# A change to a kernel

A Trainium2 kernel in Tile for eight cores. Each change is traced through the code before it is run; then its result is given, and at the end why.

## The inputs

From the reference program:

~~~python
kernel_name = 'mk_recurrent_d1_jaxref_r2_9564ea'
_drawn_inputs = setup_float32
def setup_float32(seed: int=0):
    np.random.seed(seed)
    _w = jnp.asarray
    def _L0_attn_setup():
        import jax, jax.numpy as jnp
        import numpy as np
        D_MODEL = 1024
        N_HEADS = 16
        HEAD_DIM = D_MODEL // N_HEADS
        SCALE = HEAD_DIM ** (-0.5)
        key = jax.random.key(0)
        ks = jax.random.split(key, 9)
        B, L, D = (4, 2048, D_MODEL)
        s = 1.0 / np.sqrt(D)
        inp = {'x': jax.random.normal(ks[0], (B, L, D), dtype=jnp.float32)}
        inp['Wq'] = jax.random.normal(ks[1], (D, D), dtype=jnp.float32) * s
        inp['bq'] = jnp.zeros((D,), dtype=jnp.float32)
        inp['Wk'] = jax.random.normal(ks[2], (D, D), dtype=jnp.float32) * s
        inp['bk'] = jnp.zeros((D,), dtype=jnp.float32)
        inp['Wv'] = jax.random.normal(ks[3], (D, D), dtype=jnp.float32) * s
        inp['bv'] = jnp.zeros((D,), dtype=jnp.float32)
        inp['Wo'] = jax.random.normal(ks[4], (D, D), dtype=jnp.float32) * s
        inp['bo'] = jnp.zeros((D,), dtype=jnp.float32)
        return inp
    _L0_attn_in = _L0_attn_setup()
    def _L0_ffn_setup():
        import jax, jax.numpy as jnp
        import numpy as np
        E = 8
        K = 2
        CAP = 256
        H = 1024
        F = 4096
        key = jax.random.key(0)
        ks = jax.random.split(key, 6)
        inp = {'hidden_states': jax.random.normal(ks[0], (2, 512, H), jnp.float32), 'router_w': jax.random.normal(ks[1], (E, H), jnp.float32) * (0.01 / np.sqrt(H)), 'w1': jax.random.normal(ks[2], (F, H), jnp.float32) * (1.0 / np.sqrt(H)), 'b1': jax.random.normal(ks[3], (F,), jnp.float32) * 0.01, 'w2': jax.random.normal(ks[4], (H, F), jnp.float32) * (1.0 / np.sqrt(F)), 'b2': jax.random.normal(ks[5], (H,), jnp.float32) * 0.01}
        return inp
    _L0_ffn_in = _L0_ffn_setup()
    _d = {'L0_attn_x': _L0_attn_in['x'], 'L0_attn_Wq': _L0_attn_in['Wq'], 'L0_attn_bq': _L0_attn_in['bq'], 'L0_attn_Wk': _L0_attn_in['Wk'], 'L0_attn_bk': _L0_attn_in['bk'], 'L0_attn_Wv': _L0_attn_in['Wv'], 'L0_attn_bv': _L0_attn_in['bv'], 'L0_attn_Wo': _L0_attn_in['Wo'], 'L0_attn_bo': _L0_attn_in['bo'], 'L0_ffn_router_w': _L0_ffn_in['router_w'], 'L0_ffn_w1': _L0_ffn_in['w1'], 'L0_ffn_b1': _L0_ffn_in['b1'], 'L0_ffn_w2': _L0_ffn_in['w2'], 'L0_ffn_b2': _L0_ffn_in['b2']}
    _x0 = _d['L0_attn_x']
    _d['L0_attn_x'] = jax.random.normal(jax.random.fold_in(jax.random.key(0), 1), (4, 1024, 1024), dtype=_x0.dtype)
    del _x0
    return _d
def setup_float32(seed=0):
    import zlib
    import numpy as np
    out = dict(_drawn_inputs(seed))
    spreads = {'L0_attn_bq': (0.0, 0.432),
     'L0_attn_bk': (0.0, 0.333),
     'L0_attn_bv': (0.0, 0.1),
     'L0_attn_bo': (0.0, 2.0)}
    factors = {'L0_ffn_b1': 8.0, 'L0_ffn_b2': 8.0}
    for name, (base, spread) in spreads.items():
        noise = np.random.default_rng([zlib.crc32(name.encode()), seed]).standard_normal(out[name].shape)
        drawn = base * np.exp(spread * noise) if base else spread * noise
        out[name] = jnp.asarray(drawn.astype(out[name].dtype))
    for name, factor in factors.items():
        out[name] = (out[name] * factor).astype(out[name].dtype)
    return out
def setup_inputs():
    return {k: jnp.asarray(v).astype(jnp.bfloat16) for k, v in setup_float32(0).items()}
~~~

## The kernel

This version passes the check below.

~~~python
import contextlib
import concourse.bass as bass
from concourse import mybir
from concourse.masks import make_identity, make_upper_triangular
ACT = mybir.ActivationFunctionType
ALU = mybir.AluOpType
AX = mybir.AxisListType
BF = mybir.dt.bfloat16
F32 = mybir.dt.float32
U32 = mybir.dt.uint32
I32 = mybir.dt.int32
ALL8 = ("core_a", "core_b", "hbm")
GROUPS = [list(range(8))]
NB = 4
D = 1024
CAP = 256.0
NT = 32
NQ = 4
NG = 2
H = 512
def input_shard_spec():
    return {
        "L0_attn_Wq": (ALL8, None),
        "L0_attn_Wk": (ALL8, None),
        "L0_attn_Wv": (ALL8, None),
        "L0_attn_Wo": ("hbm", None),
        "L0_attn_bq": (ALL8,),
        "L0_attn_bk": (ALL8,),
        "L0_attn_bv": (ALL8,),
        "L0_attn_bo": ("hbm",),
        "L0_ffn_w1": (ALL8, None),
        "L0_ffn_b1": (ALL8,),
        "L0_ffn_w2": (None, ALL8),
        "L0_ffn_b2": ("hbm",),
    }
def kernel(tc, ins, outs):
    nc = tc.nc
    out = outs[0]
    x = ins["L0_attn_x"]
    xrows = x[:, :, :].rearrange("b l d -> (b l) d")
    xhalf = x[:, :, :].rearrange("b l (h d) -> (b l h) d", h=2)
    orows = out[:, :, :].rearrange("b l d -> (b l) d")
    pid_s = nc.sync.partition_id()
    pid_v = nc.vector.partition_id()
    kvd = nc.dram_tensor("kvd", [NB * D, 128], BF)
    TT = nc.vector.tensor_tensor
    TS = nc.vector.tensor_scalar
    STT = nc.vector.scalar_tensor_tensor
    COPY = nc.vector.tensor_copy
    MM = nc.tensor.matmul
    def after(inst, dep):
        tc.add_manual_dep(inst.ins, dep.ins.name, mybir.DependencyInfo(
            mybir.DependencyClass.Sync, mybir.DependencyReason.DATA), reason="pace")
        return inst
    with (
        tc.sbuf_pool(name="const", bufs=1) as cp,
        tc.sbuf_pool(name="big", bufs=1) as bp,
        tc.sbuf_pool(name="work", bufs=2) as wp,
        tc.psum_pool(name="ps", bufs=2) as pp,
        contextlib.ExitStack() as early,
        contextlib.ExitStack() as late,
        tc.manual_schedule(engines={mybir.EngineType.PE}),
    ):
        ep = early.enter_context(tc.sbuf_pool(name="early", bufs=1))
        rwn = ep.tile([8, D], BF, name="rwn")
        nc.scalar.dma_start(out=rwn[:], in_=ins["L0_ffn_router_w"][:, :])
        wnat = {n: ep.tile([128, D], BF, name="n_" + n) for n in ("Wk", "Wv", "Wq")}
        nc.scalar.dma_start(out=wnat["Wk"][:], in_=ins["L0_attn_Wk"][:, :])
        xs = ep.tile([128, NB, D], BF, name="xs")
        for b in range(NB):
            nc.sync.dma_start(out=xs[:, b, :], in_=x[b, bass.ds(pid_s * 128, 128), :])
        nc.sync.dma_start(out=wnat["Wv"][:], in_=ins["L0_attn_Wv"][:, :])
        bias_b = cp.tile([128, 7], BF, name="bias_b")
        for i, n in enumerate(("bq", "bk", "bv")):
            nc.sync.dma_start(out=bias_b[:, i:i + 1], in_=ins["L0_attn_" + n][:].rearrange("(p o) -> p o", o=1))
        nc.sync.dma_start(
            out=bias_b[:, 3:7], in_=ins["L0_ffn_b1"][:].rearrange("(t p) -> p t", p=128),
            allow_slow_non_contiguous=True)
        w1n = ep.tile([128, 4, D], BF, name="w1n")
        w2n = ep.tile([128, 8, 512], BF, name="w2n")
        won = ep.tile([128, 4, D], BF, name="won")
        bob = cp.tile([128, H], BF, name="bob")
        b2b = cp.tile([128, H], BF, name="b2b")
        ident = cp.tile([128, 128], BF, name="ident")
        make_identity(nc, ident[:])
        ones = cp.tile([128, 128], BF, name="ones")
        nc.vector.memset(ones[:], 1.0)
        triu = cp.tile([128, 128], BF, name="triu")
        make_upper_triangular(nc, triu[:])
        trim = cp.tile([128, 128], BF, name="trim")
        nc.gpsimd.tensor_tensor(out=trim[:], in0=triu[:], in1=ones[:], op=ALU.subtract)
        iota = cp.tile([128, 128], BF, name="iota")
        nc.gpsimd.iota(iota[:], [[1, 128]], base=0, channel_multiplier=0, allow_small_or_imprecise_dtypes=True)
        iota8 = cp.tile([128, 8], F32, name="iota8")
        nc.gpsimd.iota(iota8[:], [[1, 8]], base=0, channel_multiplier=0, allow_small_or_imprecise_dtypes=True)
        iotp = cp.tile([128, 1], F32, name="iotp")
        nc.gpsimd.iota(iotp[:], [[0, 1]], base=0, channel_multiplier=1, allow_small_or_imprecise_dtypes=True)
        iott = cp.tile([128, NT], F32, name="iott")
        nc.gpsimd.iota(iott[:], [[1, NT]], base=0, channel_multiplier=0, allow_small_or_imprecise_dtypes=True)
        iotL = cp.tile([128, 4, 16], BF, name="iotL")
        nc.gpsimd.iota(iotL[:], [[0, 4], [1, 16]], base=1, channel_multiplier=0, allow_small_or_imprecise_dtypes=True)
        iotc = cp.tile([128, 4, 2], F32, name="iotc")
        nc.gpsimd.iota(iotc[:], [[0, 4], [1, 2]], base=0, channel_multiplier=0, allow_small_or_imprecise_dtypes=True)
        mhalf = cp.tile([128, 1], F32, name="mhalf")
        nc.vector.memset(mhalf[:], -0.5)
        onesf = cp.tile([128, H], BF, name="onesf")
        nc.vector.memset(onesf[:], 1.0)
        segm = ep.tile([128, 16, NT], BF, name="segm")
        nc.gpsimd.memset(segm[:], 1.0)
        nc.gpsimd.memset(segm[:, :, 0:1], 0.0)
        def blocks(ap, n=8):
            return [ap[:, k * 128:(k + 1) * 128] for k in range(n)]
        def transpose8(dst, srcs, eng):
            ps = pp.tile([128, 8, 128], BF, name="tps", bufs=2)
            for j, s in enumerate(srcs):
                nc.tensor.transpose(ps[:, j, :], s, ident[:])
            if eng == "A":
                return nc.scalar.copy(dst, ps[:, 0:len(srcs), :])
            return COPY(out=dst, in_=ps[:, 0:len(srcs), :])
        def ln_stats(xt, stat, rstd):
            st6 = wp.tile([128, 2, 6], F32, name="st6")
            for h in range(2):
                nc.vector.bn_stats(out=st6[:, h, :], in_=xt[:, h * 512:(h + 1) * 512])
            nc.vector.bn_aggr(out=stat, in_=st6[:])
            TS(out=rstd, in0=stat[:, 1:2], scalar1=1e-5, scalar2=None, op0=ALU.add)
            nc.gpsimd.tensor_tensor(out=rstd, in0=rstd, in1=mhalf[:], op=ALU.pow)
        def ln_apply(xt, stat, rstd):
            xn = wp.tile([128, D], BF, name="xn")
            TS(out=xn[:], in0=xt, scalar1=stat[:, 0:1], scalar2=rstd, op0=ALU.subtract, op1=ALU.mult)
            return xn
        def exchange(dst, src, stream, **kw):
            with tc.collective(replica_groups=GROUPS, shared_outs=[dst], shared_ins=[],
                               sems=1, stream=stream) as cc:
                (recv,) = cc.sems
                inc = cc.remote_dma_broadcast_einops(dst, src, remote_sem=recv, **kw)
                return cc.wait_inc(recv, inc, acquire=[dst], acquire_for_writing=[])
        stat = ep.tile([128, NB, 2], F32, name="stat")
        rstd = ep.tile([128, NB], F32, name="rstd")
        lps = pp.tile([128, NB + 1, 8], F32, name="sm", bufs=1)
        rT = {}
        xnb = {}
        xT = {}
        def raw_T(b, eng):
            rT[b] = ep.tile([128, 8, 128], BF, name="rT", bufs=2)
            transpose8(rT[b][:], blocks(xs[:, b, :]), eng)
        def logits(b):
            for k in range(8):
                MM(lps[:, b, :], lhsT=rT[b][:, k, :], rhs=rwT[:, k, :], start=(k == 0), stop=(k == 7))
        def normalize(b):
            xnb[b] = ln_apply(xs[:, b, :], stat[:, b, :], rstd[:, b:b + 1])
        def send_x(b, eng):
            xo = wp.tile([128, 8, 128], BF, name="xo", bufs=2)
            ev = transpose8(xo[:], blocks(xnb[b]), eng)
            xT[b] = bp.tile([128, 8, 8, 128], BF, name=f"xT{b}", tag="xT", bufs=4)
            exchange(xT[b][:], xo[:], "x", repeat="R p k t -> S p R k t")
            return ev
        ln_stats(xs[:, 0, :], stat[:, 0, :], rstd[:, 0:1])
        normalize(0)
        rwT = ep.tile([128, 8, 8], BF, name="rwT")
        rps = pp.tile([128, 8, 8], BF, name="tps", bufs=2)
        for k in range(8):
            nc.tensor.transpose(rps[:, k, :], rwn[:, k * 128:(k + 1) * 128], ident[:8, :8])
        nc.scalar.copy(rwT[:], rps[:])
        raw_T(0, "A")
        for k in range(8):
            MM(lps[:, NB, :], lhsT=ones[:], rhs=rwT[:, k, :], start=(k == 0), stop=(k == 7))
        send_x(0, "V")
        ln_stats(xs[:, 1, :], stat[:, 1, :], rstd[:, 1:2])
        raw_T(1, "A")
        logits(0)
        ln_stats(xs[:, 2, :], stat[:, 2, :], rstd[:, 2:3])
        raw_T(2, "A")
        logits(1)
        ln_stats(xs[:, 3, :], stat[:, 3, :], rstd[:, 3:4])
        raw_T(3, "A")
        logits(2)
        logits(3)
        lraw = ep.tile([128, NB + 1, 8], F32, name="lraw")
        COPY(out=lraw[:], in_=lps[:])
        lg = ep.tile([128, NB, 8], F32, name="lg")
        top = ep.tile([128, NB, 8], F32, name="top")
        idx = ep.tile([128, NB, 8], U32, name="idx")
        pay = ep.tile([128, NB, 4], F32, name="pay")
        ex4 = ep.tile([128, NB, 8], F32, name="ex4")
        se = ep.tile([128, NB], F32, name="se")
        TT(out=lg[:], in0=lraw[:, NB:NB + 1, :].to_broadcast([128, NB, 8]),
           in1=stat[:, :, 0:1].to_broadcast([128, NB, 8]), op=ALU.mult)
        TT(out=lg[:], in0=lraw[:, 0:NB, :], in1=lg[:], op=ALU.subtract)
        TT(out=lg[:], in0=lg[:], in1=rstd[:].unsqueeze(2).to_broadcast([128, NB, 8]), op=ALU.mult)
        for b in range(NB):
            nc.vector.max(out=top[:, b, :], in_=lg[:, b, :])
        TT(out=ex4[:], in0=top[:], in1=top[:, :, 0:1].to_broadcast([128, NB, 8]), op=ALU.subtract)
        nc.scalar.activation(ex4[:], ex4[:], ACT.Exp)
        for b in range(NB):
            nc.vector.max_index(out=idx[:, b, :], in_max=top[:, b, :], in_values=lg[:, b, :])
        COPY(out=pay[:, :, 0:2], in_=idx[:, :, 0:2])
        nc.vector.tensor_reduce(out=se[:], in_=ex4[:], axis=AX.X, op=ALU.add)
        nc.vector.reciprocal(out=se[:], in_=se[:])
        TT(out=pay[:, :, 2:4], in0=ex4[:, :, 0:2], in1=se[:].unsqueeze(2).to_broadcast([128, NB, 2]), op=ALU.mult)
        pall = ep.tile([128, 8, NB, 4], F32, name="pall")
        exchange(pall[:], pay[:], "r", repeat="R p b v -> S p R b v")
        wT = {}
        def make_wT(n, eng):
            wT[n] = cp.tile([128, 8, 128], BF, name="T_" + n)
            return transpose8(wT[n][:], blocks(wnat[n]), eng)
        make_wT("Wk", "A")
        make_wT("Wv", "A")
        bias = cp.tile([128, 7], F32, name="bias")
        COPY(out=bias[:], in_=bias_b[:])
        normalize(1)
        send_x(1, "V")
        carry = cp.tile([128, NB], F32, name="carry")
        phk = {}
        kvs = {}
        def proj(w, xt, half):
            ps = pp.tile([128, 512], F32, name="mm", bufs=3)
            for k in range(8):
                MM(ps[:], lhsT=wT[w][:, k, :], rhs=xt[:, half * 4:half * 4 + 4, k, :],
                   start=(k == 0), stop=(k == 7))
            return ps
        def phi(ps, col):
            ex = wp.tile([128, 512], BF, name="phe")
            nc.scalar.activation(ex[:], ps[:], ACT.Exp, bias=bias[:, col:col + 1])
            re = wp.tile([128, 512], BF, name="phr")
            act = nc.scalar.activation(re[:], ps[:], ACT.Relu, bias=bias[:, col:col + 1])
            ph = wp.tile([128, 512], BF, name="ph")
            STT(out=ph[:], in0=ex[:], scalar=1.0, in1=re[:], op0=ALU.min, op1=ALU.add)
            return ph, act
        def k_half(b, half):
            phk[b, half], act = phi(proj("Wk", xT[b], half), 1)
            return act
        def v_half(b, half):
            psv = proj("Wv", xT[b], half)
            kv = wp.tile([128, H], F32, name="kv")
            STT(out=kv[:], in0=psv[:], scalar=bias[:, 2:3], in1=phk[b, half][:], op0=ALU.add, op1=ALU.mult,
                accum_out=carry[:, b:b + 1] if half == 0 else None)
            kvs[b, half] = wp.tile([128, H], BF, name="kvs")
            return nc.vector.tensor_tensor_scan(
                out=kvs[b, half][:], data0=onesf[:], data1=kv[:],
                initial=(0.0 if half == 0 else carry[:, b:b + 1]), op0=ALU.mult, op1=ALU.add)
        def kv_store(b, half):
            ps = pp.tile([128, 4, 128], BF, name="kps", bufs=1)
            for j in range(4):
                nc.tensor.transpose(ps[:, j, :], kvs[b, half][:, j * 128:(j + 1) * 128], ident[:])
            kvt = wp.tile([128, 4, 128], BF, name="kvt")
            nc.scalar.copy(kvt[:], ps[:])
            r0 = b * D + half * H
            nc.sync.dma_start(out=kvd[r0:r0 + H, :].rearrange("(j p) c -> p j c", p=128), in_=kvt[:])
        a00 = k_half(0, 0)
        for ft in range(4):
            after(nc.sync.dma_start(out=w1n[:, ft, :], in_=ins["L0_ffn_w1"][ft * 128:(ft + 1) * 128, :]), a00)
        after(nc.sync.dma_start(out=wnat["Wq"][:], in_=ins["L0_attn_Wq"][:, :]), a00)
        pe = ep.tile([128, 4, NT], F32, name="pe")
        COPY(out=pe[:].rearrange("p v (b r) -> p v b r", r=8), in_=pall[:].rearrange("p r b v -> p v b r"))
        oh = ep.tile([128, 16, NT], BF, name="oh")
        for j in range(2):
            TT(out=oh[:, j * 8:(j + 1) * 8, :], in0=iota8[:].unsqueeze(2).to_broadcast([128, 8, NT]),
               in1=pe[:, j, :].unsqueeze(1).to_broadcast([128, 8, NT]), op=ALU.is_equal)
        run = ep.tile([128, 16, NT], BF, name="run")
        nc.vector.tensor_tensor_scan(
            out=run[:].rearrange("p a t -> p (a t)"), data0=segm[:].rearrange("p a t -> p (a t)"),
            data1=oh[:].rearrange("p a t -> p (a t)"), initial=0.0, op0=ALU.mult, op1=ALU.add)
        v_half(0, 0)
        pos = pp.tile([128, 16, NT], F32, name="sm", bufs=1)
        MM(pos[:], lhsT=trim[:], rhs=oh[:], start=True, stop=False)
        MM(pos[:], lhsT=ones[:], rhs=run[:], start=False, stop=False)
        MM(pos[:, 8:16, :], lhsT=ones[:], rhs=run[:, 0:8, NT - 1:NT].to_broadcast([128, 8, NT]),
           start=False, stop=True)
        kp = ep.tile([128, 16, NT], BF, name="kp")
        STT(out=kp[:], in0=pos[:], scalar=CAP, in1=oh[:], op0=ALU.is_le, op1=ALU.mult)
        kj = ep.tile([128, 2, NT], F32, name="kj")
        nc.vector.tensor_reduce(
            out=kj[:], in_=kp[:].rearrange("p (j e) t -> p j t e", j=2), axis=AX.X, op=ALU.add)
        kept = ep.tile([128, NT], BF, name="kept")
        TT(out=kept[:], in0=kj[:, 0, :], in1=kj[:, 1, :], op=ALU.max)
        krun = ep.tile([128, NT], BF, name="krun")
        nc.vector.tensor_tensor_scan(
            out=krun[:], data0=onesf[:, :NT], data1=kept[:], initial=0.0, op0=ALU.mult, op1=ALU.add)
        k_half(0, 1)
        kv_store(0, 0)
        pk = pp.tile([128, 2, NT], F32, name="sm", bufs=1)
        MM(pk[:, 0, :], lhsT=trim[:], rhs=kept[:], start=True, stop=False)
        MM(pk[:, 0, :], lhsT=ones[:], rhs=krun[:], start=False, stop=True)
        MM(pk[:, 1, :], lhsT=ones[:], rhs=kept[:], start=True, stop=True)
        si = ep.tile([128, 3, NT], I32, name="si")
        STT(out=si[:, 0, :], in0=pk[:, 0, :], scalar=127.0, in1=kept[:], op0=ALU.add, op1=ALU.mult)
        TS(out=si[:, 1, :], in0=si[:, 0, :], scalar1=127, scalar2=None, op0=ALU.bitwise_and)
        TS(out=si[:, 2, :], in0=si[:, 0, :], scalar1=7, scalar2=None, op0=ALU.arith_shift_right)
        def mine(ap):
            return ap.rearrange("p (b r) -> p b r", r=8)[:, :, bass.ds(pid_v, 1)]
        hif = ep.tile([128, NB, 1], F32, name="hif")
        COPY(out=hif[:], in_=mine(si[:, 1, :]))
        lof = ep.tile([128, NB, 1], F32, name="lof")
        COPY(out=lof[:], in_=mine(si[:, 2, :]))
        til = ep.tile([128, NB, 1], F32, name="til")
        TS(out=til[:], in0=mine(iott[:]), scalar1=1.0, scalar2=None, op0=ALU.add)
        pj = ep.tile([128, 2, NT], F32, name="pj")
        TT(out=pj[:], in0=kj[:], in1=pe[:, 2:4, :], op=ALU.mult)
        ptok = ep.tile([128, NB, 1], F32, name="ptok")
        TT(out=ptok[:], in0=mine(pj[:, 0, :]), in1=mine(pj[:, 1, :]), op=ALU.add)
        rhsB = ep.tile([128, NB, 3, 16], BF, name="rhsB")
        ohl = ep.tile([128, NB, 16], BF, name="ohl")
        TT(out=ohl[:], in0=iotL[:], in1=lof[:].to_broadcast([128, NB, 16]), op=ALU.is_equal)
        TS(out=rhsB[:, :, 0, :], in0=ohl[:], scalar1=iotp[:, 0:1], scalar2=None, op0=ALU.mult)
        TT(out=rhsB[:, :, 1, :], in0=ohl[:], in1=til[:].to_broadcast([128, NB, 16]), op=ALU.mult)
        TT(out=rhsB[:, :, 2, :], in0=ohl[:], in1=ptok[:].to_broadcast([128, NB, 16]), op=ALU.mult)
        ohh = ep.tile([128, NB, 128], BF, name="ohh")
        for b in range(NB):
            TS(out=ohh[:, b, :], in0=iota[:], scalar1=hif[:, b, 0:1], scalar2=None, op0=ALU.is_equal)
        v_half(0, 1)
        pl = pp.tile([128, 48], F32, name="sm", bufs=1)
        for b in range(NB):
            MM(pl[:], lhsT=ohh[:, b, :], rhs=rhsB[:, b, :, :], start=(b == 0), stop=(b == NB - 1))
        slo = ep.tile([128, 48], BF, name="slo")
        COPY(out=slo[:], in_=pl[:])
        sla = ep.tile([128, 8, 48], BF, name="sla")
        exchange(sla[:], slo[:], "r", repeat="R p v -> S p R v")
        k_half(1, 0)
        kv_store(0, 1)
        sl = ep.tile([128, 3, 16], F32, name="sl")
        nc.vector.tensor_reduce(out=sl[:].rearrange("p v s -> p (v s)"),
                                in_=sla[:].rearrange("p r v -> p v r"), axis=AX.X, op=ALU.add)
        tokf = ep.tile([128, 16], F32, name="tokf")
        STT(out=tokf[:], in0=sl[:, 1, :], scalar=128.0, in1=sl[:, 0, :], op0=ALU.mult, op1=ALU.add)
        tokc = ep.tile([128, 16], F32, name="tokc")
        TS(out=tokc[:], in0=tokf[:], scalar1=-128.0, scalar2=0.0, op0=ALU.add, op1=ALU.max)
        own = ep.tile([128, NG, 1], U32, name="own")
        COPY(out=own[:], in_=tokc[:].rearrange("p (g r) -> p g r", g=NG)[:, :, bass.ds(pid_v, 1)])
        xg = [ep.tile([128, D], BF, name=f"xg{g}") for g in range(NG)]
        gat = []
        for g in range(NG):
            gat.append(nc.gpsimd.indirect_dma_start(
                out=xg[g][:], out_offset=None, in_=xrows,
                in_offset=bass.IndirectOffsetOnAxis(ap=own[:, g, :], axis=0)))
        ix2 = ep.tile([128, 16, 2], F32, name="ix2")
        STT(out=ix2[:], in0=tokc[:].unsqueeze(2).to_broadcast([128, 16, 2]), scalar=2.0,
            in1=iotc[:, 0:1, :].to_broadcast([128, 16, 2]), op0=ALU.mult, op1=ALU.add)
        own2 = cp.tile([128, NQ, 1], U32, name="own2")
        COPY(out=own2[:], in_=ix2[:].rearrange("p (q j) c -> p q (j c)", q=NQ)[:, :, bass.ds(pid_v, 1)])
        hp2 = ep.tile([128, 16, 2], F32, name="hp2")
        TS(out=hp2[:], in0=sl[:, 2, :].unsqueeze(2).to_broadcast([128, 16, 2]),
           scalar1=0.5, scalar2=None, op0=ALU.mult)
        hp = cp.tile([128, NQ, 1], F32, name="hp")
        COPY(out=hp[:], in_=hp2[:].rearrange("p (q j) c -> p q (j c)", q=NQ)[:, :, bass.ds(pid_v, 1)])
        tok = cp.tile([128, 16], U32, name="tok")
        COPY(out=tok[:], in_=tokc[:])
        toks = cp.tile([128, 16], U32, name="toks")
        tk2 = ep.tile([128, 16], F32, name="tk2")
        TS(out=tk2[:], in0=sl[:, 1, :], scalar1=0.5, scalar2=32768.0, op0=ALU.is_lt, op1=ALU.mult)
        STT(out=toks[:], in0=tokf[:], scalar=-128.0, in1=tk2[:], op0=ALU.add, op1=ALU.add)
        fl = ep.tile([128, 2, NT], F32, name="fl")
        STT(out=fl[:, 0, :], in0=pk[:, 1, :], scalar=0.0, in1=iott[:], op0=ALU.is_gt, op1=ALU.mult)
        TS(out=fl[:, 1, :], in0=pk[:, 1, :], scalar1=128.0, scalar2=64.0, op0=ALU.is_ge, op1=ALU.mult)
        TT(out=fl[:, 1, :], in0=fl[:, 1, :], in1=iott[:], op=ALU.add)
        flm = ep.tile([128, 2], F32, name="flm")
        nc.vector.tensor_reduce(out=flm[:, 0:1], in_=fl[:, 0, :], axis=AX.X, op=ALU.max)
        nc.vector.tensor_reduce(out=flm[:, 1:2], in_=fl[:, 1, :], axis=AX.X, op=ALU.min)
        fli = cp.tile([128, 2], I32, name="fli")
        COPY(out=fli[:], in_=flm[:])
        normalize(2)
        send_x(2, "V")
        v_half(1, 0)
        k_half(1, 1)
        kv_store(1, 0)
        gstat = cp.tile([128, NG, 2], F32, name="gstat")
        grstd = cp.tile([128, NG], F32, name="grstd")
        gT = []
        def send_g(g):
            ln_stats(xg[g][:], gstat[:, g, :], grstd[:, g:g + 1])
            xn = ln_apply(xg[g][:], gstat[:, g, :], grstd[:, g:g + 1])
            xo = wp.tile([128, 8, 128], BF, name="xo", bufs=2)
            ev = transpose8(xo[:], blocks(xn), "V")
            gT.append(bp.tile([128, 8, 8, 128], BF, name=f"gT{g}", tag="xT", bufs=4))
            exchange(gT[g][:], xo[:], "x", repeat="R p k t -> S p R k t")
            return ev
        v_half(1, 1)
        send_g(0)
        kv_store(1, 1)
        make_wT("Wq", "A")
        k_half(2, 0)
        w1T = cp.tile([128, 4, 8, 128], BF, name="w1T")
        ev = send_g(1)
        after(nc.sync.dma_start(out=w2n[:], in_=ins["L0_ffn_w2"][:, :].rearrange("(t p) f -> p t f", p=128)), ev)
        v_half(2, 0)
        for ft in range(4):
            ev = transpose8(w1T[:, ft, :, :], blocks(w1n[:, ft, :]), "AV"[ft % 2])
        after(nc.sync.dma_start(out=won[:], in_=ins["L0_attn_Wo"][:, :].rearrange("(t p) d -> p t d", p=128)), ev)
        after(nc.sync.dma_start(out=bob[:], in_=ins["L0_attn_bo"][:].partition_broadcast(128)), ev)
        after(nc.sync.dma_start(out=b2b[:], in_=ins["L0_ffn_b2"][:].partition_broadcast(128)), ev)
        normalize(3)
        send_x(3, "V")
        kv_store(2, 0)
        last = nc.values_load(fli[0:1, 0:1], min_val=0, max_val=NT - 1,
                              skip_runtime_bounds_check_because="a tile index from a max over 0..31")
        def kv_half(b, half):
            k_half(b, half)
            v_half(b, half)
            kv_store(b, half)
        with tc.If(last >= 20):
            kv_half(2, 1)
            with tc.If(last >= 24):
                kv_half(3, 0)
                with tc.If(last >= 28):
                    kv_half(3, 1)
        first = nc.sync.value_load(fli[0:1, 1:2], min_val=0, max_val=127)
        copies = iter(range(NT))
        def copy_tile(dep):
            t = next(copies, None)
            if t is not None:
                after(nc.sync.dma_start(
                    out=orows[t * 128:(t + 1) * 128, :], in_=xrows[t * 128:(t + 1) * 128, :], cond=(first <= t)), dep)
        w2T = cp.tile([128, 4, D], BF, name="w2T")
        for hh in range(4):
            ps = pp.tile([128, 4, 2, 128], BF, name="tps", bufs=2)
            for ft in range(4):
                for j in range(2):
                    nc.tensor.transpose(ps[:, ft, j, :], w2n[:, 2 * hh + j, ft * 128:(ft + 1) * 128], ident[:])
            o = w2T[:, :, hh * 256:(hh + 1) * 256]
            if hh % 2:
                COPY(out=o, in_=ps[:].rearrange("p f j h -> p f (j h)"))
            else:
                nc.scalar.copy(o, ps[:].rearrange("p f j h -> p f (j h)"))
        woT = cp.tile([128, 8, H], BF, name="woT")
        for et in range(4):
            transpose8(woT[:, :, et * 128:(et + 1) * 128], blocks(won[:, et, :]), "AV"[et % 2])
        early.close()
        lp = late.enter_context(tc.sbuf_pool(name="late", bufs=1, reuse_waits="tile"))
        xf = [lp.tile([128, H], BF, name=f"xf{q}") for q in range(NQ)]
        kvg, pq, ctr, hT, s2 = {}, {}, {}, {}, {}
        def gather_kv(g):
            kvg[g] = lp.tile([128, 8, 128], BF, name="kvg", bufs=2)
            for r in range(8):
                nc.gpsimd.indirect_dma_start(
                    out=kvg[g][:, r, :], out_offset=None, in_=kvd[:, :],
                    in_offset=bass.IndirectOffsetOnAxis(ap=tok[:, g * 8 + r:g * 8 + r + 1], axis=0))
        def gather_x(q):
            nc.gpsimd.indirect_dma_start(
                out=xf[q][:], out_offset=None, in_=xhalf,
                in_offset=bass.IndirectOffsetOnAxis(ap=own2[:, q, :], axis=0))
        def q_proj(g):
            pq[g] = [phi(proj("Wq", gT[g], half), 0)[0] for half in range(2)]
        def context(g):
            kps = pp.tile([128, 8, 128], BF, name="tps", bufs=2)
            for r in range(8):
                nc.tensor.transpose(kps[:, r, :], kvg[g][:, r, :], ident[:])
            ctx = lp.tile([128, 4, 2, 2, 128], BF, name="ctx")
            for half in range(2):
                STT(out=ctx[:, :, 0, half, :], in0=kps[:, half * 4:half * 4 + 4, :], scalar=0.125,
                    in1=pq[g][half][:].rearrange("p (r t) -> p r t", t=128), op0=ALU.mult, op1=ALU.mult)
            nc.gpsimd.tensor_copy(out=ctx[:, :, 1, :, :], in_=ctx[:, :, 0, :, :])
            ctr[g] = lp.tile([128, 8, 2, 128], BF, name="ctr", bufs=2)
            exchange(ctr[g][:], ctx[:].rearrange("p j c h t -> p (j c) h t"), "c",
                     rearrange="R p S h t -> S p R h t")
        def ffn1(q):
            hT[q] = lp.tile([128, 4, H], BF, name="hT", bufs=2)
            for ft in range(4):
                ps = pp.tile([128, 512], F32, name="mm", bufs=3)
                for k in range(8):
                    MM(ps[:], lhsT=w1T[:, ft, k, :], rhs=gT[q // 2][:, (q % 2) * 4:(q % 2) * 4 + 4, k, :],
                       start=(k == 0), stop=(k == 7))
                act = nc.scalar.activation(hT[q][:, ft, :], ps[:], ACT.Gelu, bias=bias[:, 3 + ft:4 + ft])
                copy_tile(act)
        def ffn2(q):
            yt = lp.tile([128, 4, 2, H], BF, name="yt", bufs=2)
            for j in range(4):
                for c in range(2):
                    ps = pp.tile([128, 512], F32, name="mm", bufs=3)
                    for ft in range(4):
                        MM(ps[:], lhsT=hT[q][:, ft, j * 128:(j + 1) * 128], rhs=w2T[:, ft, c * H:c * H + H],
                           start=(ft == 0), stop=(ft == 3))
                    if c:
                        ev = COPY(out=yt[:, j, c, :], in_=ps[:])
                    else:
                        ev = nc.scalar.copy(yt[:, j, c, :], ps[:])
                    copy_tile(ev)
            yr = lp.tile([128, 8, H], BF, name="yr", bufs=2)
            exchange(yr[:], yt[:].rearrange("p j c e -> p (j c) e"), "y", rearrange="R p S e -> S p R e")
            return yr
        def out_proj(q):
            sps = pp.tile([128, H], F32, name="sps", bufs=1)
            for r in range(8):
                MM(sps[:], lhsT=ctr[q // 2][:, r, q % 2, :], rhs=woT[:, r, :], start=(r == 0), stop=(r == 7))
            s2[q] = lp.tile([128, H], F32, name="s2", bufs=2)
            TT(out=s2[q][:], in0=sps[:], in1=bob[:], op=ALU.add)
        def finish(q, yr):
            TT(out=yr[:, 0:4, :], in0=yr[:, 0:4, :], in1=yr[:, 4:8, :], op=ALU.add)
            TT(out=yr[:, 0:2, :], in0=yr[:, 0:2, :], in1=yr[:, 2:4, :], op=ALU.add)
            f = lp.tile([128, H], F32, name="f")
            TT(out=f[:], in0=yr[:, 0, :], in1=yr[:, 1, :], op=ALU.add)
            TT(out=f[:], in0=f[:], in1=b2b[:], op=ALU.add)
            th = lp.tile([128, H], F32, name="th")
            nc.scalar.activation(th[:], f[:], ACT.Tanh, scale=hp[:, q, 0:1])
            STT(out=f[:], in0=th[:], scalar=1.0, in1=f[:], op0=ALU.add, op1=ALU.mult)
            STT(out=f[:], in0=f[:], scalar=hp[:, q, 0:1], in1=s2[q][:], op0=ALU.mult, op1=ALU.mult)
            res = lp.tile([128, H], BF, name="res", bufs=2)
            TT(out=res[:], in0=f[:], in1=xf[q][:], op=ALU.add)
            og = lp.tile([128, 8, H], BF, name="og", bufs=2)
            exchange(og[:], res[:], "o", repeat="R p e -> S p R e")
            return og
        def scatter(q, og):
            for j in range(4):
                sc = nc.gpsimd.indirect_dma_start(
                    out=orows, out_offset=bass.IndirectOffsetOnAxis(
                        ap=toks[:, q * 4 + j:q * 4 + j + 1], axis=0),
                    in_=og[:, 2 * j:2 * j + 2, :].rearrange("p c e -> p (c e)"), in_offset=None,
                    bounds_check=NB * D - 1, oob_is_err=False)
                tc.declare_no_dep(sc.ins, group="scatter", reason="distinct rows")
                tc.add_to_no_dep_group("scatter", sc.ins)
        q_proj(0)
        gather_kv(0)
        ffn1(0)
        context(0)
        gather_x(0)
        gather_x(1)
        y0 = ffn2(0)
        q_proj(1)
        gather_kv(1)
        ffn1(1)
        context(1)
        out_proj(0)
        gather_x(2)
        gather_x(3)
        o0 = finish(0, y0)
        y1 = ffn2(1)
        out_proj(1)
        ffn1(2)
        scatter(0, o0)
        o1 = finish(1, y1)
        out_proj(2)
        y2 = ffn2(2)
        scatter(1, o1)
        ffn1(3)
        out_proj(3)
        o2 = finish(2, y2)
        y3 = ffn2(3)
        scatter(2, o2)
        o3 = finish(3, y3)
        scatter(3, o3)
~~~

## The check

Each version is built for the chip and then run in the instruction-level simulator with its race detector on. The run must end, and the outputs must be finite and agree with the reference within bounds. A version can fail by a data race, a semaphore race, a deadlock, NaN or inf, wrong values, a read of memory that it has not written, or a refusal by the build. The simulator fills memory that was never written with NaN and refuses most reads of bytes that still belong to an earlier tile. Tile gives a tile its slot at its first write; tiles of one tag take their slots in the order in which the code first writes them, while other ready work may be reordered; a deadlock over slots is found when the kernel is built.

## Change 1, to the kernel above

~~~diff
--- before.py
+++ after.py
@@ -59,7 +59,8 @@
         tc.psum_pool(name="ps", bufs=2) as pp,
         contextlib.ExitStack() as early,
         contextlib.ExitStack() as late,
-        tc.manual_schedule(engines={mybir.EngineType.PE}),
+        tc.manual_schedule(engines={mybir.EngineType.PE, mybir.EngineType.DVE,
+                                    mybir.EngineType.Activation, mybir.EngineType.Pool}),
     ):
         ep = early.enter_context(tc.sbuf_pool(name="early", bufs=1))
         rwn = ep.tile([8, D], BF, name="rwn")
@@ -117,10 +118,15 @@
             if eng == "A":
                 return nc.scalar.copy(dst, ps[:, 0:len(srcs), :])
             return COPY(out=dst, in_=ps[:, 0:len(srcs), :])
-        def ln_stats(xt, stat, rstd):
-            st6 = wp.tile([128, 2, 6], F32, name="st6")
-            for h in range(2):
-                nc.vector.bn_stats(out=st6[:, h, :], in_=xt[:, h * 512:(h + 1) * 512])
+        def ln_part(xt, h, st6=None):
+            if st6 is None:
+                st6 = wp.tile([128, 2, 6], F32, name="st6")
+            nc.vector.bn_stats(out=st6[:, h, :], in_=xt[:, h * 512:(h + 1) * 512])
+            return st6
+        def ln_stats(xt, stat, rstd, st6=None):
+            if st6 is None:
+                st6 = ln_part(xt, 0)
+            ln_part(xt, 1, st6)
             nc.vector.bn_aggr(out=stat, in_=st6[:])
             TS(out=rstd, in0=stat[:, 1:2], scalar1=1e-5, scalar2=None, op0=ALU.add)
             nc.gpsimd.tensor_tensor(out=rstd, in0=rstd, in1=mhalf[:], op=ALU.pow)
@@ -155,7 +161,9 @@
             exchange(xT[b][:], xo[:], "x", repeat="R p k t -> S p R k t")
             return ev
         ln_stats(xs[:, 0, :], stat[:, 0, :], rstd[:, 0:1])
+        part = ln_part(xs[:, 1, :], 0)
         normalize(0)
+        ln_stats(xs[:, 1, :], stat[:, 1, :], rstd[:, 1:2], part)
         rwT = ep.tile([128, 8, 8], BF, name="rwT")
         rps = pp.tile([128, 8, 8], BF, name="tps", bufs=2)
         for k in range(8):
@@ -165,7 +173,6 @@
         for k in range(8):
             MM(lps[:, NB, :], lhsT=ones[:], rhs=rwT[:, k, :], start=(k == 0), stop=(k == 7))
         send_x(0, "V")
-        ln_stats(xs[:, 1, :], stat[:, 1, :], rstd[:, 1:2])
         raw_T(1, "A")
         logits(0)
         ln_stats(xs[:, 2, :], stat[:, 2, :], rstd[:, 2:3])
@@ -365,21 +372,23 @@
         gstat = cp.tile([128, NG, 2], F32, name="gstat")
         grstd = cp.tile([128, NG], F32, name="grstd")
         gT = []
-        def send_g(g):
+        def norm_g(g):
             ln_stats(xg[g][:], gstat[:, g, :], grstd[:, g:g + 1])
-            xn = ln_apply(xg[g][:], gstat[:, g, :], grstd[:, g:g + 1])
+            return ln_apply(xg[g][:], gstat[:, g, :], grstd[:, g:g + 1])
+        def send_g(g, xn):
             xo = wp.tile([128, 8, 128], BF, name="xo", bufs=2)
             ev = transpose8(xo[:], blocks(xn), "V")
             gT.append(bp.tile([128, 8, 8, 128], BF, name=f"gT{g}", tag="xT", bufs=4))
             exchange(gT[g][:], xo[:], "x", repeat="R p k t -> S p R k t")
             return ev
+        xn = norm_g(0)
         v_half(1, 1)
-        send_g(0)
+        send_g(0, xn)
         kv_store(1, 1)
         make_wT("Wq", "A")
         k_half(2, 0)
         w1T = cp.tile([128, 4, 8, 128], BF, name="w1T")
-        ev = send_g(1)
+        ev = send_g(1, norm_g(1))
         after(nc.sync.dma_start(out=w2n[:], in_=ins["L0_ffn_w2"][:, :].rearrange("(t p) f -> p t f", p=128)), ev)
         v_half(2, 0)
         for ft in range(4):
~~~

### Trace

1. The diff, hunk by hunk.
 - Hunk 1: `tc.manual_schedule(engines=...)` grows from PE alone to PE, DVE, Activation and Pool. It touches no buffer, but it alters the instruction order of three more engines.
 - Hunk 2: `ln_stats` is split into `ln_part(xt, h, st6=None)` and `ln_stats(..., st6=None)`. Tag "st6", pool `work`, 2 slots.
 - Hunks 3 and 4: the first half of the x1 statistics comes before `normalize(0)` and the rest after it; the old call after `send_x(0, "V")` goes. Touches `xs[:, 1, :]`, `stat[:, 1, :]`, `rstd[:, 1:2]`.
 - Hunk 5: `send_g` is split. `norm_g(0)` is placed before `v_half(1, 1)`, and `norm_g(1)` is evaluated at the `send_g(1, ...)` call. Tags "st6", "xn", "xo", "xT".

2. Hunk 2, values. With no `st6`, `ln_stats` calls `ln_part(xt, 0)`, which allocates [128, 2, 6] and writes `st6[:, 0, :]` from columns 0..511. Then `ln_part(xt, 1, st6)` writes `st6[:, 1, :]` from 512..1023. `bn_aggr` reads both halves. These are the same two writes as the old loop, with the same operands on VectorE. Closed by `ln_part(xt, 1, st6)`.

3. Hunks 3 and 4. Trip 0: tile A of "st6" is written twice and read by `bn_aggr`. Then `part` takes tile B with half 0 of x1. `normalize(0)` writes xn #0. `ln_stats(..., part)` writes half 1 of B and aggregates it. The next "st6" tile is for x2 and needs A, whose last read is already past. Who writes `xs[:, 1, :]`? The sync DMA with b = 1, traced earlier. `rstd[:, 0:1]` is completed by the Pool `pow`, whose `mhalf` input comes from an earlier VectorE memset. `normalize(1)` still comes after the new statistics position. Closed.

4. Hunk 5. The order of "xn" is x0, x1, x2, g0, g1, x3 on two slots. g0 needs x1's slot, last read by the transposes in `send_x(1, "V")`; g1 needs x2's, read in `send_x(2, "V")`; x3 needs g0's, read in `send_g(0, xn)`, which precedes. `xg[0]` is written by the indirect DMA traced before `norm_g(0)`. The outer name `xn` does not disturb the local `xn` in `ln_apply`. "xT" has four slots: x0, x1, x2, g0, then g1 on x0's slot (last read in `v_half(0, 1)`), then x3 on x1's (last read in `v_half(1, 1)`). Both reads precede. Closed.

5. Hunk 1. Question: with VectorE held to the written order, does any tile need a slot whose old tile is last read later on that same engine? Formerly VectorE work was free to be reordered, and only PE followed the text. Each shared tag must be walked.

6. Tags with several slots.
 - "tps" (2): every transpose group is followed by its own copy inside the same helper or loop, `rps` by `nc.scalar.copy(rwT[:], rps[:])`, and `kps` in `context` by its two STTs.
 - "mm" (3): each proj result is consumed in `phi` or `v_half` before three more are written.
 - "ph": `phk[b, half]` is read by `v_half(b, half)`. The order is k00, v00, k01, v01, k10, v10 and so on, so at most one `phk` tile is open.
 - "kvs": kvs(0,0) is written, read by `kv_store(0, 0)`, then kvs(0,1) is written. kvs(1,0) is stored before kvs(1,1). kvs(1,1) is stored before kvs(2,0).
 These close, since each last read stands before the reuse.

7. Tag "sm", PSUM, `bufs=1`. Is the tag taken from `name`? Counting banks by name: "tps" 2 × 2 KiB, "sm" 1, "mm" 3, "kps" 1, "sps" 1, which is 8. The Trainium skill's PSUM page gives 8 banks per partition. So `lps`, `pos`, `pk` and `pl` share one bank slot; separate slots would exceed 8.
 - `lps` → `pos`: last read of lps is `COPY(out=lraw[:], in_=lps[:])`, before pos. Closed.
 - `pos` → `pk`: last read of pos is the `kp` STT, before pk. Closed.
 - `pk` → `pl`: pk is read by `STT(out=si[:, 0, :], in0=pk[:, 0, :], ...)`, before pl. But `MM(pk[:, 1, :], lhsT=ones[:], rhs=kept[:], ...)` also has readers: `STT(out=fl[:, 0, :], in0=pk[:, 1, :], scalar=0.0, ...)` and `TS(out=fl[:, 1, :], in0=pk[:, 1, :], scalar1=128.0, ...)`. Both stand after `toks`, long after `MM(pl[:], lhsT=ohh[:, b, :], ...)`.

8. Following that. pl gets its slot at its first write, the b = 0 matmul, and that slot is pk's. It is released only after all accessors of pk, the two `fl` instructions included. In the written VectorE order come `ohh`, the `v_half(0, 1)` work, `COPY(out=slo[:], in_=pl[:])`, the `sl` reduce, `tokf`, `tokc`, `own`, `ix2`, `hp`, `tok`, `toks`, and then `fl`.
 - PE: matmul into pl waits for the release of pk.
 - Release of pk waits for `fl[:, 0, :]` and `fl[:, 1, :]` on VectorE.
 - VectorE: `fl` stands behind `COPY(out=slo[:], in_=pl[:])`.
 - That COPY waits for the pl matmuls.
 This is a cycle of PE and VectorE, the same on every core and for any data.

9. Does anything break it? In the version before, `fl` depended only on pk, `iott` and its own tile, so free scheduling of VectorE could place it ahead of the `slo` copy. No hunk moves `fl`, adds a second "sm" slot or moves `slo`. Both `fl` readers of pk are `nc.vector` calls, so no other engine can take them. The suspicion stands.

10. Correction to the scope of step 6: its walk concerned tags with two or more slots and "kps", where each transpose group is copied in `kv_store`. "sps" (1) has its copy in `out_proj`. The late tags are not reached first. `yr` for q and `s2[q]` are consumed by `finish(q, ...)` before a third tile is needed. "ctr" (2) needs no third tile. No earlier cycle appears.

11. Weighing. The statistics split and the `norm_g` move keep values and slots intact. The enlarged manual schedule makes the `slo` copy precede the last reads of pk while pl needs pk's only slot. It does not depend on timing, and it is met while instructions are ordered and slots handed out, before simulation. The forecast is a deadlock over slot "sm", found by the build.

Verdict before the run: it deadlocks (chance of passing: 3 in 100).

### Result

The version deadlocked.

~~~text
concourse.bass_interp.DeadlockException: Deadlock detected!
Tile sm_502 (needed by I-503, InstMatmult from kernel.py::320) is waiting for a slot of tag 'sm' (without tag= or offset=, a tile's tag is its name) of pool 'ps' (bufs=1); all of that tag's slots are held by sm_460.
If the tiles on a line above must be live at the same time, raise bufs= for their tag or give some of them another tag.
Core 0, ins I-504, InstMatmult from kernel.py::320 deadlocked waiting for instruction I-503, InstMatmult from kernel.py::320 to start in instruction I-504
Core 0, ins I-505, InstMatmult from kernel.py::320 deadlocked waiting for instruction I-504, InstMatmult from kernel.py::320 to start in instruction I-505
Core 0, ins I-508, InstTensorCopy from kernel.py::322 deadlocked waiting for instruction I-506, InstMatmult from kernel.py::320 to complete in instruction I-508
Core 0, ins I-512, InstRemoteDMABroadcastHostgenTriggerAnt from kernel.py::141 deadlocked waiting for instruction I-508, InstTensorCopy from kernel.py::322 to complete in instruction I-512
Core 0, ins I-513, InstRemoteWaitInc from kernel.py::142 deadlocked waiting for instruction I-512, InstRemoteDMABroadcastHostgenTriggerAnt from kernel.py::141 to complete in instruction I-513
Core 0, ins I-515, InstMatmult from kernel.py::225 deadlocked waiting for instruction I-506, InstMatmult from kernel.py::320 to start in instruction I-515
Core 0, ins I-516, InstMatmult from kernel.py::225 deadlocked waiting for instruction I-515, InstMatmult from kernel.py::225 to start in instruction I-516
Core 0, ins I-517, InstMatmult from kernel.py::225 deadlocked waiting for instruction I-516, InstMatmult from kernel.py::225 to start in instruction I-517
Core 0, ins I-518, InstMatmult from kernel.py::225 deadlocked waiting for inst
~~~

## Trying a fix

Steps 7 and 8 found this: sm_502 is `pl`, sm_460 is `pk`, I-503 is the first `pl` matmul, and I-508 is the `slo` copy that VectorE must pass before `fl`. Both `fl` reads of `pk` must precede `pl`; a second "sm" bank would exceed eight.

~~~diff
--- before.py
+++ after.py
@@ -294,4 +294,7 @@
         TS(out=si[:, 1, :], in0=si[:, 0, :], scalar1=127, scalar2=None, op0=ALU.bitwise_and)
         TS(out=si[:, 2, :], in0=si[:, 0, :], scalar1=7, scalar2=None, op0=ALU.arith_shift_right)
+        fl = ep.tile([128, 2, NT], F32, name="fl")
+        STT(out=fl[:, 0, :], in0=pk[:, 1, :], scalar=0.0, in1=iott[:], op0=ALU.is_gt, op1=ALU.mult)
+        TS(out=fl[:, 1, :], in0=pk[:, 1, :], scalar1=128.0, scalar2=64.0, op0=ALU.is_ge, op1=ALU.mult)
         def mine(ap):
             return ap.rearrange("p (b r) -> p b r", r=8)[:, :, bass.ds(pid_v, 1)]
@@ -356,7 +359,4 @@
         TS(out=tk2[:], in0=sl[:, 1, :], scalar1=0.5, scalar2=32768.0, op0=ALU.is_lt, op1=ALU.mult)
         STT(out=toks[:], in0=tokf[:], scalar=-128.0, in1=tk2[:], op0=ALU.add, op1=ALU.add)
-        fl = ep.tile([128, 2, NT], F32, name="fl")
-        STT(out=fl[:, 0, :], in0=pk[:, 1, :], scalar=0.0, in1=iott[:], op0=ALU.is_gt, op1=ALU.mult)
-        TS(out=fl[:, 1, :], in0=pk[:, 1, :], scalar1=128.0, scalar2=64.0, op0=ALU.is_ge, op1=ALU.mult)
         TT(out=fl[:, 1, :], in0=fl[:, 1, :], in1=iott[:], op=ALU.add)
         flm = ep.tile([128, 2], F32, name="flm")
~~~

All VectorE reads of `pk` now precede `pl`, so its slot frees without the `slo` copy. `fl` keeps its operands, values and single SBUF tile; no space total changes. The other shared tags, late ones included, have their last uses written before reuse, so no second slot cycle is expected. The remaining risk is a fault under the enlarged manual schedule that the build stopped before showing, likely around collectives or the If arms. Chance of passing: 87 in 100.

The patched version passed the check.

The run confirms that the early `fl` reads free the slot; the patched version was not run on a chip. It cures the fault and keeps the whole change, giving up only the late place of two VectorE instructions. "Both `fl` reads of `pk` must precede `pl`" holds for the order in which they run; as a rule for the order of the code it is too strict: on VectorE they need only be written ahead of `COPY(out=slo[:], in_=pl[:])`. Another place is before `v_half(0, 1)`.

## Why change 1 failed

A slot is released only after every accessor of its tile, so with one slot each engine held to the written order must reach its last read of the old tile before anything there that depends on the new one. The rule is Tile's. Before the change VectorE was not held to the text, and the `fl` readers, which need only `pk`, `iott` and their own tile, could go first.

On a chip. The build stops while the instructions are being ordered, so no program exists and nothing reaches a chip.

The trace in hindsight. The forecast of the trace was right. Steps 7 and 8 decided it: the late `fl` readers of `pk`, then the cycle through the `slo` copy. Step 10 is wrong to count the tag "kps" among those that step 6 walked: step 6 names only the variable `kps` in `context`, whose tag is "tps". That "kps" is copied in `kv_store` is step 10's own finding, and it is right.

Step 8's release "only after all accessors" fits the message, which shows the slot still held, and the patch, which moves only the `fl` allocation and its two reads of `pk`. The result settles step 7's question whether the tag is the name. It does not settle the late tags, which step 10 only sampled; the patched version, which passed, shows no slot deadlock in them.

To carry over. When a change puts a further engine under manual scheduling, walk each shared tag, whatever its bufs, and check that no use of an old tile, on any engine, waits through data or through the written order for an instruction that depends on the tile that takes its slot. On a held engine, every use of the old tile must be written before the first instruction there that depends on that new tile.
